# A change to a kernel

A Trainium2 kernel in Tile for eight cores. Each change is traced through the code before it is run; then its result is given, and at the end why.

## The kernel

This version passes the check below. Parts that the changes do not touch are left out, as marked.

~~~python
from concourse import bass, mybir
from concourse.kernels.custom_comms.mesh import (
    tile_mesh_allgather_device,
    tile_mesh_alltoall_device,
)
from concourse.masks import make_identity
A = ("core_a", "core_b", "hbm")
BF = mybir.dt.bfloat16
F32 = mybir.dt.float32
U32 = mybir.dt.uint32
I32 = mybir.dt.int32
SEED = float(0x5F3759DF - 0x400000)
ACT = mybir.ActivationFunctionType
OP = mybir.AluOpType
AX = mybir.AxisListType
G8 = [list(range(8))]
T = 112
D = 512
M = 375
KT = 125
I = 352
CAP = 64
BOUND = 4.0
ISH = 88
# ... lines 25 to 40 left out
def kernel(tc, ins, outs):
    nc = tc.nc
    V, S, P, TE = nc.vector, nc.scalar, nc.gpsimd, nc.tensor
    with tc.sbuf_pool(name="sb", bufs=1) as sb:
        def tl(shape, dt, name, tag=None, bufs=1):
            return sb.tile(shape, dt, name=name, tag=tag or name, bufs=bufs)
        n_ps = [0]
        cur = [None]
        def ptile(shape, dt, name, tag, bufs):
            n_ps[0] += 1
            return cur[0].tile(shape, dt, name=f"{name}_{n_ps[0]}", tag=tag, bufs=bufs)
        def pbig(shape, name):
            return ptile(shape, F32, name, "big", 2)
        def pmid(shape, dt, name):
            return ptile(shape, dt, name, "mid", 2)
        def psml(shape, dt, name):
            return ptile(shape, dt, name, "sml", 1)
        def pfil(shape, dt, name):
            return ptile(shape, dt, name, "fil", 1)
        n_st = [0]
        def st():
            n_st[0] += 1
            return f"s{n_st[0]}"
        n_ev = [0]
        def evac(out, in_, eng=None):
            if eng is None:
                eng = "v" if n_ev[0] % 2 == 0 else "s"
                n_ev[0] += 1
            if eng == "v":
                V.tensor_copy(out=out, in_=in_)
            else:
                S.copy(out=out, in_=in_)
        xb = tl([T, D], BF, "xb")
        nc.sync.dma_start(out=xb[:], in_=ins["x"][0])
        wqkv_n = []
        for i, k in enumerate(("Q", "K", "V")):
# ... lines 77 to 87 stand in the diff
        make_identity(nc, ident[:])
        mask = tl([T, T], BF, "mask")
        P.memset(mask[:], 0.0)
        P.affine_select(out=mask[:], in_=mask[:], compare_op=OP.is_ge, fill=NEG, base=0, pattern=[[-1, T]], channel_multiplier=1)
        warm = tl([128, 1], F32, "warm")
        P.memset(warm[:], 0.0)
        S.activation(out=warm[:], in_=warm[:], func=ACT.Exp)
# ... lines 95 to 122 stand in the diff
                V.bn_stats(out=st[:], in_=src)
                st = st[:]
            mv = tl([T, 2], F32, f"mv{name}")
            V.bn_aggr(out=mv[:], in_=st)
            rs = tl([T, 2], F32, f"rs{name}")
            V.tensor_scalar_add(out=rs[:, 0:1], in0=mv[:, 1:2], scalar1=1e-5)
            P.tensor_tensor(out=rs[:, 1:2], in0=rs[:, 0:1], in1=mhalf[:], op=OP.pow)
            xn = tl([T, D], BF, f"xn{name}")
            V.tensor_scalar(out=xn[:], in0=src, scalar1=mv[:, 0:1], scalar2=rs[:, 1:2], op0=OP.subtract, op1=OP.mult)
            return xn, mv
        def transpose_tokens(xn, name):
            pt = psml([128, 4, T], BF, f"pt{name}")
            for c in range(4):
                TE.transpose(pt[:, c, :], xn[:, c * 128:(c + 1) * 128], ident[0:T, 0:T])
# ... lines 137 to 139 left out
        with tc.psum_pool(name="ps1", bufs=1) as ps1:
            with tc.manual_schedule(engines={mybir.EngineType.PE}):
                cur[0] = ps1
                xn1, mv1 = layernorm(xb[:], "1")
                xt1 = transpose_tokens(xn1, "1")
# ... lines 145 to 150 stand in the diff
                wo_n = tl([128, 4, 256], BF, "won")
                late(wo_n[:], wo_n[0:1, 0, 0:1], ins["L0_attn_W_O"].rearrange("(c p) f -> p c f", p=128))
                sg_n = tl([ISH, 2, D], BF, "sgn")
                late(sg_n[:, 0, :], sg_n[0:1, 0, 0:1], ins["L0_ffn_shared_gate"][:, :])
                late(sg_n[:, 1, :], sg_n[0:1, 1, 0:1], ins["L0_ffn_shared_up"][:, :])
                sd_n = tl([128, 4, ISH], BF, "sdn")
# ... lines 157 to 179 stand in the diff
                V.bn_aggr(out=mvw[:], in_=stw[:])
                V.tensor_scalar(out=xw_n[:, 0, :], in0=xw_n[:, 0, :], scalar1=mvw[:, 0:1], scalar2=None, op0=OP.subtract)
                pt = psml([128, 3, 4, 64], BF, "ptx")
                for w in (1, 2, 0):
                    for c in range(4):
                        TE.transpose(pt[:, w, c, :], xw_n[:, w, c * 128:(c + 1) * 128], ident[0:64, 0:64])
                xw_s = tl([128, 768], BF, "xws")
                evac(xw_s[:], pt[:].rearrange("p w c j -> p (w c j)"), "s")
# ... lines 188 to 199 stand in the diff
                P.memset(vtok[:, :, :, 128:129], 1.0)
                zT = tl([128, 2, 8, T], BF, "zT")
                zr = tl([128, 2, 8, T], BF, "zr")
                negm = tl([T, 16], F32, "negm")
                def a_qk(h):
                    for w, dst, sc in ((wT[0], qT, 128.0**-0.5), (wT[1], kT, None)):
                        pp = pbig([128, 2, 512], "pqk")
                        for half in range(2):
                            for c in range(4):
                                TE.matmul(
                                    pp[:, half, 0:448].rearrange("p (b t) -> p b t", b=4),
                                    lhsT=w[:, c, h * 128:(h + 1) * 128],
                                    rhs=xnTv[:, half * 4:half * 4 + 4, c, :],
                                    start=c == 0,
                                    stop=c == 3,
                                )
                        o = dst[:, h, :].rearrange("p (a f) -> p a f", a=2)
                        if sc is not None:
                            S.mul(out=o, in_=pp[:, :, 0:448], mul=sc)
                        else:
                            evac(o, pp[:, :, 0:448], "v" if h == 0 else "s")
                def a_v():
                    for bp in range(2):
                        pp = pbig([T, 2, 512], "pv")
                        for j in range(4):
                            b = bp * 4 + j
                            for c in range(4):
                                TE.matmul(pp[:, j // 2, (j % 2) * 256:(j % 2) * 256 + 256], lhsT=xnTv[:, b, c, :], rhs=wT[2][:, c, :], start=c == 0, stop=c == 3)
                        evac(vtok[:, bp * 4:bp * 4 + 4, :, 0:128], pp[:].rearrange("p a (b h f) -> p (a b) h f", b=2, h=2), "s" if bp == 0 else "v")
# ... lines 229 to 251 stand in the diff
                def a_s3(g):
                    h = g // 2
                    pz = pbig([T, 2, 512], "pz")
# ... lines 255 to 264 stand in the diff
                    zn = zns[g]
                    pt = psml([128, 4, T], BF, "ptz")
# ... lines 267 to 272 stand in the diff
                    for f in range(2):
                        TE.transpose(pt[:, f, c * 128:(c + 1) * 128], wo_n[:, c, f * 128:(f + 1) * 128], ident[:])
                wo_s = tl([128, 2 * D], BF, "wos")
                evac(wo_s[:], pt[:].rearrange("p f d -> p (f d)"))
# ... lines 277 to 288 stand in the diff
                kTx = tl([128, 8, M], BF, "kTx")
                def kv_proj(k):
                    pp = pbig([KT, 2, 512], "pkv")
                    for w in range(2):
                        for c in range(4):
                            TE.matmul(pp[:, w, :].rearrange("p (r j) -> p r j", r=8), lhsT=cT[:, c, k, :], rhs=xwTv[:, :, 1 + w, c, :], start=c == 0, stop=c == 3)
                    kv = pp[:].rearrange("p w (h d t) -> p (w h) d t", h=16, t=2)
                    S.copy(out=kraw[:, k], in_=kv[:, :, :, 0])
                    evac(vaug[:, k, :, 0:16], kv[:, :, :, 1])
# ... lines 298 to 401 stand in the diff
                V.tensor_reduce(out=nok[:], in_=pc[:], axis=AX.X, op=OP.add)
                xbad = tl([1, 1], I32, "xbad")
                V.tensor_scalar(out=xbad[:], in0=nok[:], scalar1=256.0, scalar2=None, op0=OP.not_equal)
        with tc.psum_pool(name="ps2", bufs=1, reuse_waits="tile") as ps2:
            cur[0] = ps2
            x2 = tl([T, D], F32, "x2")
            st3 = tl([T, 2, 6], F32, "st3")
            def x_probs(kt_, q, bias, pe, u):
                pST = ptile([KT, 2, 512], F32, "xST", "xs", 2)
                for k in range(3):
                    for i2 in range(2):
                        i = 2 * u + i2
                        TE.matmul(pST[:, i2, k * T:(k + 1) * T], lhsT=kt_[32 * i:32 * i + 32, k * KT:(k + 1) * KT], rhs=q[32 * i:32 * i + 32, :], start=True, stop=True, tile_position=(32 * i, 0))
                S.activation(out=pe[:, 2 * u:2 * u + 2].rearrange("p i k t -> p i (k t)"), in_=pST[:, :, 0:3 * T], func=ACT.Exp, bias=bias)
            def x_values(va, pe):
                po = ptile([128, T], F32, "po", "po", 1)
# ... lines 418 to 424 left out
            def x_finish(n, pt):
                g0, g1 = PIECE[n]
                nh = 4 * (g1 - g0)
                ds_ = slice(g0 * 64, g1 * 64)
                p = pt[n][:, 0:g1 - g0, :].rearrange("p g (i d) -> p (g i) d", i=4)
                rc = tl([T, 24], F32, f"xrc{n}")
                V.reciprocal(out=rc[:, 0:nh], in_=p[:, :, 16])
                at = tl([T, 24, 16], F32, f"xat{n}")
                V.tensor_tensor(out=at[:, 0:nh, :], in0=p[:, :, 0:16], in1=rc[:, 0:nh].unsqueeze(2).to_broadcast([T, nh, 16]), op=OP.mult)
                V.tensor_tensor(out=x2[:, ds_], in0=x1[:, ds_], in1=at[:, 0:nh, :].rearrange("p h d -> p (h d)"), op=OP.add)
                V.bn_stats(out=st3[:, n, :], in_=x2[:, ds_])
            CH = ((0, 128), (128, 128), (256, 96))
            egT = tl([128, 2, 4, I], BF, "egT")
            def eg_trans(i, cp):
                pt = ptile([128, 2, 512], BF, "pte", "fil", 1)
                for cc in range(2):
# ... lines 441 to 454 stand in the diff
                def x_trans(g):
                    n = 0 if g < 6 else 1
# ... lines 457 to 462 stand in the diff
                    if g >= 2:
                        x_trans(g - 2)
# ... lines 465 to 485 stand in the diff
                with tc.For_i(0, 8) as g:
                    fq = tl([128, 1, T], BF, "fq")
                    nc.sync.dma_start(out=fq[:], in_=qTx[:, bass.ds(g, 1), :])
                    fk = tl([128, 1, M], BF, "fk")
                    nc.sync.dma_start(out=fk[:], in_=kTx[:, bass.ds(g, 1), :])
                    fv = tl([KT, 3, 4, 32], BF, "fv")
                    nc.sync.dma_start(out=fv[:], in_=vaug[:, :, bass.ds(g * 4, 4), :])
                    fp = tl([T, 4, 32], BF, "fp")
                    nc.sync.dma_start(out=fp[:], in_=qpad[:, bass.ds(g * 4, 4), :])
                    for u in range(2):
                        pS = ptile([T, 2, 512], F32, "xS", "xs", 2)
                        for i2 in range(2):
                            i = u * 2 + i2
                            TE.matmul(pS[:, i2, 0:M], lhsT=fq[32 * i:32 * i + 32, 0, :], rhs=fk[32 * i:32 * i + 32, 0, :], start=True, stop=True, tile_position=(32 * i, 0))
                        V.tensor_reduce(out=fp[:, 2 * u:2 * u + 2, 16:17], in_=pS[:, :, 0:M], axis=AX.X, op=OP.max, negate=True)
                    pq2 = ptile([128, T], BF, "ptq2", "fil", 1)
                    TE.transpose(pq2[:], fp[:].rearrange("p h d -> p (h d)"), ident[0:T, 0:T])
# ... lines 503 to 509 left out
                    frc = tl([T, 4], F32, "frc")
# ... lines 511 to 517 left out
        with tc.psum_pool(name="ps3", bufs=1, reuse_waits="tile") as ps3:
            cur[0] = ps3
            with tc.manual_schedule(engines={mybir.EngineType.PE}):
                xn3, _ = layernorm(x2[:], "3", st3[:].rearrange("p a f -> p (a f)"))
# ... lines 522 to 535 left out
                hsh = tl([ISH, 8, T], BF, "hsh")
                shg = {}
                def shared_up(q, js):
                    if q not in shg:
                        shg[q] = [pmid([ISH, 448], F32, "psg") for _ in range(2)]
                    for j in js:
                        r = q * 4 + j
                        for w in range(2):
                            for c in range(4):
                                TE.matmul(shg[q][w][:, j * T:(j + 1) * T], lhsT=sgTv[:, r, c, w, :], rhs=xt3[:, c, :], start=c == 0, stop=c == 3)
                def shared_act(q):
                    si = tl([ISH, 448], BF, f"ssi{q}")
                    S.activation(out=si[:], in_=shg[q][0][:], func=ACT.Silu)
                    V.tensor_tensor(out=hsh[:, q * 4:q * 4 + 4, :].rearrange("p r t -> p (r t)"), in0=shg[q][1][:], in1=si[:], op=OP.mult)
                nm = tl([T, 1], F32, "nm")
                V.tensor_scalar_mul(out=nm[:], in0=m8[:, 0:1], scalar1=-1.0)
                ex = tl([T, 8], F32, "ex")
                den = tl([T, 1], F32, "den")
                S.activation(out=ex[:], in_=m8[:], func=ACT.Exp, bias=nm[:], accum_out=den[:])
                shared_up(0, (0, 1))
# ... lines 556 to 562 stand in the diff
                V.tensor_tensor(out=put[:], in0=iotas[:].unsqueeze(1).to_broadcast([T, 8, CAP]), in1=slot[:].unsqueeze(2).to_broadcast([T, 8, CAP]), op=OP.is_equal)
                xs = tl([128, 8, 4, CAP], BF, "xs", tag="zr")
                for cp in range(2):
                    pd = pbig([128, 2, 512], "pd")
                    for cc in range(2):
                        c = cp * 2 + cc
                        TE.matmul(pd[:, cc, :], lhsT=xn3[:, c * 128:(c + 1) * 128], rhs=put[:].rearrange("p e s -> p (e s)"), start=True, stop=True)
                    for cc in range(2):
                        evac(xs[:, :, cp * 2 + cc, :], pd[:, cc, :].rearrange("p (e s) -> p e s", e=8), "v" if cc == 0 else "s")
                xr = tl([128, 8, 4 * CAP], BF, "xr", tag="zT")
                tile_mesh_alltoall_device(tc, xr[:], xs[:].rearrange("p e c s -> p e (c s)"), replica_groups=G8, stream=st())
                xrv = xr[:].rearrange("p r (c s) -> p r c s", c=4)
# ... lines 575 to 582 stand in the diff
                V.tensor_scalar_mul(out=pr[:], in0=ex[:, 0:2], scalar1=rd[:])
                s2 = tl([T, 1], F32, "s2")
                V.tensor_scalar(out=s2[:], in0=pr[:, 0:1], scalar1=pr[:, 1:2], scalar2=1e-20, op0=OP.add, op1=OP.add)
                rs2 = tl([T, 1], F32, "rs2")
                V.reciprocal(out=rs2[:], in_=s2[:])
# ... lines 588 to 592 left out
                V.tensor_scalar(out=c1[:], in0=iota8[:], scalar1=i8f[:, 1:2], scalar2=wts[:, 1:2], op0=OP.is_equal, op1=OP.mult)
                cmb = tl([T, 8], F32, "cmb")
                V.tensor_tensor(out=cmb[:], in0=c0[:], in1=c1[:], op=OP.add)
                putw = tl([T, 8, 2, CAP], BF, "putw", tag="vtok")
                for u in range(2):
                    V.tensor_tensor(out=putw[:, :, u, :], in0=put[:], in1=cmb[:].unsqueeze(2).to_broadcast([T, 8, CAP]), op=OP.mult)
                pt = psml([128, 8, T], BF, "ptw")
                for e in range(8):
                    TE.transpose(pt[:, e, :], putw[:, e].rearrange("p u s -> p (u s)"), ident[0:T, 0:T])
                gat = tl([128, 8, T], BF, "gat")
                evac(gat[:], pt[:], "s")
                over = tl([T, 8], BF, "over")
                V.tensor_scalar(out=over[:], in0=slot[:], scalar1=float(CAP), scalar2=None, op0=OP.is_gt)
                wov = tl([T, 8], F32, "wov")
                V.tensor_tensor(out=wov[:], in0=cmb[:], in1=over[:], op=OP.mult)
                po8 = pfil([1, 8], F32, "po8")
                TE.matmul(po8[:], lhsT=ones[0:T, :], rhs=over[:], start=True, stop=True)
                nov = tl([1, 1], F32, "nov")
# ... lines 611 to 620 stand in the diff
                    for w in range(2):
                        for c in range(4):
                            TE.matmul(pg[0:n, w, :].rearrange("p (r s) -> p r s", r=8), lhsT=egT[:, w, c, o:o + n], rhs=xrv[:, :, c, :], start=c == 0, stop=c == 3)
# ... lines 624 to 629 stand in the diff
                def down(c, ms):
                    for m in ms:
                        o, n = CH[m]
                        for r in range(8):
                            for dh in range(2):
                                d0 = c * 256 + dh * 128
                                TE.matmul(pys[c][64 * dh:64 * dh + 64, r, :], lhsT=hT[0:n, m, r * CAP:(r + 1) * CAP], rhs=edT[0:n, m, d0:d0 + 128], start=m == 0 and r % 4 == 0, stop=m == 2 and r % 4 == 3, tile_position=(0, 64 * dh))
                def send(c):
                    evac(y[:, c, 0:4, :], pys[c][:, 0:4, :], "v")
                    evac(y[:, c, 4:8, :], pys[c][:, 4:8, :], "s")
                    tile_mesh_alltoall_device(tc, yr[:, c], y[:, c], replica_groups=G8, stream=st())
# ... lines 641 to 699 left out
~~~

## The check

Each version is built for the chip and then run in the instruction-level simulator with its race detector on. The run must end, and the outputs must be finite and agree with the reference within bounds. A version can fail by a data race, a semaphore race, a deadlock, NaN or inf, wrong values, a read of memory that it has not written, or a refusal by the build. The simulator fills memory that was never written with NaN and refuses most reads of bytes that still belong to an earlier tile. Tile gives a tile its slot at its first write; tiles of one tag take their slots in the order in which the code first writes them, while other ready work may be reordered; a deadlock over slots is found when the kernel is built.

## Change 1, to the kernel above

~~~diff
--- before.py
+++ after.py
@@ -77,11 +77,11 @@
             w = tl([128, 2, D], BF, f"w{k}n")
             nc.scalar.dma_start(out=w[:], in_=ins[f"L0_attn_W_{k}"].rearrange("h p d -> p h d"))
             wqkv_n.append(w)
-        ctx_n = tl([KT, 3, D], BF, "ctxn")
-        nc.sync.dma_start(out=ctx_n[:], in_=ins["ctx_2048"][0].rearrange("(k p) d -> p k d", p=KT))
         xw_n = tl([64, 3, D], BF, "xwn")
         for i, k in enumerate(("q", "k", "v")):
             nc.sync.dma_start(out=xw_n[:, i, :], in_=ins[f"L0_xattn_W{k}"][:, :])
+        ctx_n = tl([KT, 3, D], BF, "ctxn")
+        nc.sync.dma_start(out=ctx_n[:], in_=ins["ctx_2048"][0].rearrange("(k p) d -> p k d", p=KT))
         mhalf = tl([T, 1], F32, "mhalf")
         P.memset(mhalf[:], -0.5)
         ident = tl([128, 128], BF, "ident")
@@ -95,28 +95,14 @@
         kpad = tl([KT, 3, 32, 32], BF, "kpad")
         V.memset(kpad[:].rearrange("p k h d -> p (k h d)").bitcast(F32), 0.0)
         V.memset(kpad[:, :, :, 16:17], 1.0)
-        qpad = tl([T, 32, 32], BF, "qpad")
-        P.memset(qpad[:].rearrange("p h d -> p (h d)").bitcast(F32), 0.0)
         vaug = tl([KT, 3, 32, 32], BF, "vaug")
         S.mul(out=vaug[:].rearrange("p k h d -> p (k h d)").bitcast(F32), in_=warm[0:KT, :].to_broadcast([KT, 1536]), mul=0.0)
-        P.memset(vaug[:, :, :, 16:17], 1.0)
-        tri = tl([T, T], BF, "tri")
-        P.memset(tri[:], 1.0)
-        P.affine_select(out=tri[:], in_=tri[:], compare_op=OP.is_ge, fill=0.0, base=0, pattern=[[1, T]], channel_multiplier=-1)
-        iotas = tl([T, CAP], F32, "iotas")
-        P.iota(iotas[:], pattern=[[1, CAP]], base=1, channel_multiplier=0, allow_small_or_imprecise_dtypes=True)
-        ones = tl([128, 1], BF, "ones")
-        P.memset(ones[:], 1.0)
-        nbound = tl([KT, 1], F32, "nbound")
-        P.memset(nbound[:], -BOUND)
-        iota8 = tl([T, 8], F32, "iota8")
-        P.iota(iota8[:], pattern=[[1, 8]], base=0, channel_multiplier=0, allow_small_or_imprecise_dtypes=True)
         def rsqrt(y, hx, tmp):
             V.tensor_scalar(out=y.bitcast(I32), in0=hx.bitcast(I32), scalar1=-0.5, scalar2=SEED, op0=OP.mult, op1=OP.add)
-            for _ in range(2):
-                V.tensor_tensor(out=tmp, in0=y, in1=y, op=OP.mult)
-                V.tensor_tensor(out=tmp, in0=tmp, in1=hx, op=OP.mult)
-                V.scalar_tensor_tensor(out=y, in0=tmp, scalar=1.5, in1=y, op0=OP.subtract, op1=OP.mult)
+            V.tensor_tensor(out=tmp, in0=y, in1=y, op=OP.mult)
+            V.tensor_tensor(out=tmp, in0=tmp, in1=hx, op=OP.mult)
+            V.scalar_tensor_tensor(out=tmp, in0=tmp, scalar=5.0 / 3.0, in1=tmp, op0=OP.subtract, op1=OP.mult)
+            V.scalar_tensor_tensor(out=y, in0=tmp, scalar=1.25, in1=y, op0=OP.add, op1=OP.mult)
         def layernorm(src, name, st=None):
             if st is None:
                 st = tl([T, 6], F32, f"st{name}")
@@ -145,6 +131,20 @@
                 xnT = tl([128, 8, 4 * T], BF, "xnT")
                 tile_mesh_allgather_device(tc, xnT[:], xt1[:].rearrange("p c t -> p (c t)"), "R p f -> S p R f", replica_groups=G8, stream=st())
                 xnTv = xnT[:].rearrange("p r (c t) -> p r c t", c=4)
+                qpad = tl([T, 32, 32], BF, "qpad")
+                P.memset(qpad[:].rearrange("p h d -> p (h d)").bitcast(F32), 0.0)
+                P.memset(vaug[:, :, :, 16:17], 1.0)
+                tri = tl([T, T], BF, "tri")
+                P.memset(tri[:], 1.0)
+                P.affine_select(out=tri[:], in_=tri[:], compare_op=OP.is_ge, fill=0.0, base=0, pattern=[[1, T]], channel_multiplier=-1)
+                iotas = tl([T, CAP], F32, "iotas")
+                P.iota(iotas[:], pattern=[[1, CAP]], base=1, channel_multiplier=0, allow_small_or_imprecise_dtypes=True)
+                ones = tl([128, 1], BF, "ones")
+                P.memset(ones[:], 1.0)
+                nbound = tl([KT, 1], F32, "nbound")
+                P.memset(nbound[:], -BOUND)
+                iota8 = tl([T, 8], F32, "iota8")
+                P.iota(iota8[:], pattern=[[1, 8]], base=0, channel_multiplier=0, allow_small_or_imprecise_dtypes=True)
                 def late(t, first, src):
                     P.tensor_copy(out=first, in_=xt1[0:1, 0, 0:1])
                     nc.sync.dma_start(out=t, in_=src)
@@ -157,23 +157,17 @@
                 late(sd_n[:], sd_n[0:1, 0, 0:1], ins["L0_ffn_shared_down"].rearrange("(c p) f -> p c f", p=128))
                 gw_n = tl([8, D], BF, "gwn")
                 late(gw_n[:], gw_n[0:1, 0:1], ins["L0_ffn_gate_w"][:, :])
-                eg_n = tl([128, 2, 3, D], BF, "egn")
-                me = nc.sync.partition_id()
-                for i, k in enumerate(("gate", "up")):
-                    w = ins[f"L0_ffn_expert_{k}"][bass.ds(me, 1), :, :]
-                    late(eg_n[:, i, 0:2, :], eg_n[0:1, i, 0, 0:1], w[:, 0:256, :].rearrange("e (c p) d -> p (e c) d", p=128))
-                    late(eg_n[0:96, i, 2, :], eg_n[0:1, i, 2, 0:1], w[:, 256:352, :].rearrange("e p d -> p (e d)"))
-                ed_n = tl([128, 4, I], BF, "edn")
-                late(ed_n[:], ed_n[0:1, 0, 0:1], ins["L0_ffn_expert_down"][bass.ds(me, 1), :, :].rearrange("e (c p) f -> p (e c) f", p=128))
                 wT = []
-                for i, k in enumerate(("Q", "K", "V")):
-                    pt = (psml if i == 1 else pfil)([128, 4, 256], BF, f"ptw{k}")
+                def w_trans(i):
+                    pt = (psml if i == 1 else pfil)([128, 4, 256], BF, "ptw")
                     for h in range(2):
                         for c in range(4):
                             TE.transpose(pt[:, c, h * 128:(h + 1) * 128], wqkv_n[i][:, h, c * 128:(c + 1) * 128], ident[:])
-                    w = tl([128, 4, 256], BF, f"w{k}T")
-                    evac(w[:], pt[:])
+                    w = tl([128, 4, 256], BF, f"w{i}T")
+                    evac(w[:], pt[:], "s" if i == 0 else "v")
                     wT.append(w)
+                w_trans(0)
+                w_trans(1)
                 stw = tl([64, 6], F32, "stw")
                 V.bn_stats(out=stw[:], in_=xw_n[:, 0, :])
                 mvw = tl([64, 2], F32, "mvw")
@@ -188,12 +182,6 @@
                 xwT = tl([128, 8, 768], BF, "xwT")
                 tile_mesh_allgather_device(tc, xwT[:], xw_s[:], "R p f -> S p R f", replica_groups=G8, stream=st())
                 xwTv = xwT[:].rearrange("p r (w c j) -> p r w c j", w=3, c=4)
-                cT = tl([128, 4, 3, KT], BF, "cT")
-                for k in range(3):
-                    pt = (psml if k == 1 else pfil)([128, 4, 128], BF, "ptc")
-                    for c in range(4):
-                        TE.transpose(pt[:, c, 0:KT], ctx_n[:, k, c * 128:(c + 1) * 128], ident[0:KT, 0:KT])
-                    evac(cT[:, :, k, :], pt[:, :, 0:KT])
                 qT = tl([128, 2, 8 * T], BF, "qT")
                 kT = tl([128, 2, 8 * T], BF, "kT")
                 vtok = tl([T, 8, 2, 129], BF, "vtok")
@@ -229,23 +217,14 @@
                 def sl(g, j):
                     a = (g % 2) * 4 + j
                     return slice(a * T, a * T + T)
-                lms, pes, zns = {}, {}, {}
-                def a_s1(g):
-                    h = g // 2
-                    pS = pmid([T, 4, T], F32, "pS")
-                    for j in range(4):
-                        TE.matmul(pS[:, j, :], lhsT=qT[:, h, sl(g, j)], rhs=kT[:, h, sl(g, j)], start=True, stop=False)
-                        TE.matmul(pS[:, j, :], lhsT=ident[0:T, 0:T], rhs=mask[:], start=False, stop=True)
-                    V.tensor_reduce(out=negm[:, g * 4:g * 4 + 4], in_=pS[:], axis=AX.X, op=OP.max, negate=True)
-                    lm = tl([T, 4, T], BF, f"lm{g}", tag="lm", bufs=2)
-                    V.tensor_tensor(out=lm[:], in0=mask[:].unsqueeze(1).to_broadcast([T, 4, T]), in1=negm[:, g * 4:g * 4 + 4].unsqueeze(2).to_broadcast([T, 4, T]), op=OP.add)
-                    lms[g] = lm
+                pes, zns = {}, {}
+                rcs = tl([T, 16], F32, "rcs")
                 def a_s2(g):
                     h = g // 2
                     pST = pmid([T, 4, T], F32, "pST")
                     for j in range(4):
                         TE.matmul(pST[:, j, :], lhsT=kT[:, h, sl(g, j)], rhs=qT[:, h, sl(g, j)], start=True, stop=False)
-                        TE.matmul(pST[:, j, :], lhsT=lms[g][:, j, :], rhs=ident[0:T, 0:T], start=False, stop=True)
+                        TE.matmul(pST[:, j, :], lhsT=mask[:], rhs=ident[0:T, 0:T], start=False, stop=True)
                     pe = tl([T, 4, T], BF, f"pe{g}", tag="pe", bufs=2)
                     S.activation(out=pe[:], in_=pST[:], func=ACT.Exp)
                     pes[g] = pe
@@ -255,10 +234,10 @@
                     for j in range(4):
                         TE.matmul(pz[:, j // 2, (j % 2) * 129:(j % 2) * 129 + 129], lhsT=pes[g][:, j, :], rhs=vtok[:, (g % 2) * 4 + j, h, :], start=True, stop=True)
                     pzv = pz[:, :, 0:258].rearrange("p a (b f) -> p a b f", b=2)
-                    rc = tl([T, 2, 2], F32, f"rc{g}", tag="rc", bufs=2)
-                    V.reciprocal(out=rc[:], in_=pzv[:, :, :, 128])
+                    rc = rcs[:, 4 * g:4 * g + 4].rearrange("p (a b) -> p a b", a=2)
+                    V.reciprocal(out=rc, in_=pzv[:, :, :, 128])
                     zn = tl([T, 2, 2, 128], BF, f"zn{g}", tag="zn", bufs=2)
-                    V.tensor_tensor(out=zn[:], in0=pzv[:, :, :, 0:128], in1=rc[:].unsqueeze(3).to_broadcast([T, 2, 2, 128]), op=OP.mult)
+                    V.tensor_tensor(out=zn[:], in0=pzv[:, :, :, 0:128], in1=rc.unsqueeze(3).to_broadcast([T, 2, 2, 128]), op=OP.mult)
                     zns[g] = zn
                 def a_s4(g):
                     h = g // 2
@@ -267,6 +246,52 @@
                     for j in range(4):
                         TE.transpose(pt[:, j, :], zn[:, j // 2, j % 2, :], ident[0:T, 0:T])
                     S.copy(out=zT[:, h, (g % 2) * 4:(g % 2) * 4 + 4, :], in_=pt[:])
+                def self_check(h):
+                    r = rcs[:, 8 * h:8 * h + 8]
+                    cl = tl([T, 8], F32, f"cl{h}")
+                    V.tensor_scalar(out=cl[:], in0=r, scalar1=1e-30, scalar2=1e20, op0=OP.max, op1=OP.min)
+                    ok = tl([T, 8], BF, f"ok{h}")
+                    V.tensor_tensor(out=ok[:], in0=cl[:], in1=r, op=OP.is_equal)
+                    pk = pfil([1, 8], F32, "pok")
+                    TE.matmul(pk[:], lhsT=ones[0:T, :], rhs=ok[:], start=True, stop=True)
+                    nk = tl([1, 1], F32, f"nk{h}")
+                    V.tensor_reduce(out=nk[:], in_=pk[:], axis=AX.X, op=OP.add)
+                    bad = tl([1, 1], I32, f"sbad{h}")
+                    V.tensor_scalar(out=bad[:], in0=nk[:], scalar1=8.0 * T, scalar2=None, op0=OP.not_equal)
+                    return bad
+                def self_exact(h, bad):
+                    bad_v = nc.values_load(bad[0:1, 0:1], min_val=0, max_val=1)
+                    with tc.If(bad_v > 0):
+                        with tc.For_i(0, 8) as b:
+                            fq = tl([128, 1, T], BF, f"sfq{h}", tag="sfq")
+                            nc.sync.dma_start(out=fq[:], in_=qT[:, h:h + 1, bass.ds(b * T, T)])
+                            fk = tl([128, 1, T], BF, f"sfk{h}", tag="sfk")
+                            nc.sync.dma_start(out=fk[:], in_=kT[:, h:h + 1, bass.ds(b * T, T)])
+                            fv = tl([T, 1, 129], BF, f"sfv{h}", tag="sfv")
+                            nc.sync.dma_start(out=fv[:], in_=vtok[:, bass.ds(b, 1), h, :])
+                            pS = pmid([T, T], F32, "fS")
+                            TE.matmul(pS[:], lhsT=fq[:, 0, :], rhs=fk[:, 0, :], start=True, stop=False)
+                            TE.matmul(pS[:], lhsT=ident[0:T, 0:T], rhs=mask[:], start=False, stop=True)
+                            ng = tl([T, 1], F32, f"sng{h}", tag="sng")
+                            V.tensor_reduce(out=ng[:], in_=pS[:], axis=AX.X, op=OP.max, negate=True)
+                            lm = tl([T, T], BF, f"slm{h}", tag="slm")
+                            V.tensor_scalar(out=lm[:], in0=mask[:], scalar1=ng[:], scalar2=None, op0=OP.add)
+                            pST = pmid([T, T], F32, "fST")
+                            TE.matmul(pST[:], lhsT=fk[:, 0, :], rhs=fq[:, 0, :], start=True, stop=False)
+                            TE.matmul(pST[:], lhsT=lm[:], rhs=ident[0:T, 0:T], start=False, stop=True)
+                            fpe = tl([T, T], BF, f"spe{h}", tag="spe")
+                            S.activation(out=fpe[:], in_=pST[:], func=ACT.Exp)
+                            pz = pmid([T, 129], F32, "fz")
+                            TE.matmul(pz[:], lhsT=fpe[:], rhs=fv[:, 0, :], start=True, stop=True)
+                            frc = tl([T, 1], F32, f"src{h}", tag="src")
+                            V.reciprocal(out=frc[:], in_=pz[:, 128:129])
+                            fz = tl([T, 128], BF, f"sfz{h}", tag="sfz")
+                            V.tensor_scalar(out=fz[:], in0=pz[:, 0:128], scalar1=frc[:], scalar2=None, op0=OP.mult)
+                            pt = psml([128, T], BF, "ftz")
+                            TE.transpose(pt[:], fz[:], ident[0:T, 0:T])
+                            fzt = tl([128, 1, T], BF, f"szt{h}", tag="szt")
+                            S.copy(out=fzt[:, 0, :], in_=pt[:])
+                            nc.sync.dma_start(out=zT[:, h, bass.ds(b, 1), :], in_=fzt[:])
                 a_qk(0)
                 pt = pfil([128, 2, D], BF, "pto")
                 for c in range(4):
@@ -277,12 +302,30 @@
                 woT = tl([128, 8, 2 * D], BF, "woT")
                 tile_mesh_allgather_device(tc, woT[:], wo_s[:], "R p f -> S p R f", replica_groups=G8, stream=st())
                 woTv = woT[:].rearrange("p r (f d) -> p r f d", f=2)
+                def late2(t, first, src):
+                    P.tensor_copy(out=first, in_=wo_s[0:1, 0:1])
+                    nc.sync.dma_start(out=t, in_=src)
+                eg_n = tl([128, 2, 3, D], BF, "egn")
+                me = nc.sync.partition_id()
+                for i, k in enumerate(("gate", "up")):
+                    w = ins[f"L0_ffn_expert_{k}"][bass.ds(me, 1), :, :]
+                    late2(eg_n[:, i, 0:2, :], eg_n[0:1, i, 0, 0:1], w[:, 0:256, :].rearrange("e (c p) d -> p (e c) d", p=128))
+                    late2(eg_n[0:96, i, 2, :], eg_n[0:1, i, 2, 0:1], w[:, 256:352, :].rearrange("e p d -> p (e d)"))
+                ed_n = tl([128, 4, I], BF, "edn")
+                late2(ed_n[:], ed_n[0:1, 0, 0:1], ins["L0_ffn_expert_down"][bass.ds(me, 1), :, :].rearrange("e (c p) f -> p (e c) f", p=128))
+                w_trans(2)
+                cT = tl([128, 4, 3, KT], BF, "cT")
+                for k in range(3):
+                    pt = (psml if k == 1 else pfil)([128, 4, 128], BF, "ptc")
+                    for c in range(4):
+                        TE.transpose(pt[:, c, 0:KT], ctx_n[:, k, c * 128:(c + 1) * 128], ident[0:KT, 0:KT])
+                    evac(cT[:, :, k, :], pt[:, :, 0:KT])
                 a_v()
-                a_s1(0)
-                a_s1(1)
-                a_qk(1)
                 a_s2(0)
                 a_s2(1)
+                a_qk(1)
+                a_s3(0)
+                a_s3(1)
                 kraw = tl([KT, 3, 32, 16], F32, "kraw")
                 ssk = tl([KT, 3, 32], F32, "ssk")
                 rk = tl([KT, 2, 96], F32, "rk")
@@ -298,104 +341,93 @@
                     sq = tl([KT, 32, 16], F32, f"sqk{k}", tag="sqk", bufs=2)
                     S.activation(out=sq[:], in_=kraw[:, k], func=ACT.Square)
                     V.tensor_reduce(out=ssk[:, k, :], in_=sq[:], axis=AX.X, op=OP.add)
+                sskf = ssk[:].rearrange("p k h -> p (k h)")
+                def k_norm(k0, k1):
+                    o = slice(k0 * 32, k1 * 32)
+                    V.tensor_scalar(out=sskf[:, o], in0=sskf[:, o], scalar1=16e-6, scalar2=0.5, op0=OP.add, op1=OP.mult)
+                    rsqrt(rk[:, 0, o], sskf[:, o], rk[:, 1, o])
+                    for k in range(k0, k1):
+                        V.scalar_tensor_tensor(out=kpad[:, k, :, 0:16], in0=kraw[:, k], scalar=1.5, in1=rk[:, 0, k * 32:k * 32 + 32].unsqueeze(2).to_broadcast([KT, 32, 16]), op0=OP.mult, op1=OP.mult)
+                def k_trans(k):
+                    pt = pfil([128, 8, 128], BF, "ptk")
+                    for g in range(8):
+                        TE.transpose(pt[:, g, 0:KT], kpad[:, k, 4 * g:4 * g + 4, :].rearrange("p h d -> p (h d)"), ident[0:KT, 0:KT])
+                    evac(kTx[:, :, k * KT:(k + 1) * KT], pt[:, :, 0:KT], "s")
+                a_s2(2)
+                a_s2(3)
                 kv_proj(0)
-                a_s3(0)
-                a_s3(1)
-                a_s1(2)
-                a_s1(3)
+                sbad0 = self_check(0)
                 a_s4(0)
                 a_s4(1)
+                kv_proj(1)
+            self_exact(0, sbad0)
+            with tc.manual_schedule(engines={mybir.EngineType.PE}):
                 tile_mesh_alltoall_device(tc, zr[:, 0], zT[:, 0], replica_groups=G8, stream=st())
-                kv_proj(1)
-                a_s2(2)
-                a_s2(3)
-                pt = pfil([128, 4, 2, ISH], BF, "ptsg")
-                for i in range(2):
-                    for c in range(4):
-                        TE.transpose(pt[:, c, i, :], sg_n[:, i, c * 128:(c + 1) * 128], ident[0:ISH, 0:ISH])
-                sg_s = tl([128, 4 * 2 * ISH], BF, "sgs")
-                evac(sg_s[:], pt[:].rearrange("p c w j -> p (c w j)"))
-                sgT = tl([128, 8, 4 * 2 * ISH], BF, "sgT")
-                tile_mesh_allgather_device(tc, sgT[:], sg_s[:], "R p f -> S p R f", replica_groups=G8, stream=st())
-                sgTv = sgT[:].rearrange("p r (c w j) -> p r c w j", c=4, w=2)
-                pt = pfil([ISH, D], BF, "ptsd")
-                for c in range(4):
-                    TE.transpose(pt[:, c * 128:(c + 1) * 128], sd_n[:, c, :], ident[:])
-                sd_s = tl([ISH, D], BF, "sds")
-                evac(sd_s[:], pt[:])
-                sdT = tl([ISH, 8, D], BF, "sdT")
-                tile_mesh_allgather_device(tc, sdT[:], sd_s[:], "R p f -> S p R f", replica_groups=G8, stream=st())
-                gwT = tl([128, 4, 8], BF, "gwT")
-                pt = pfil([128, 4, 8], BF, "ptg")
-                for c in range(4):
-                    TE.transpose(pt[:, c, :], gw_n[:, c * 128:(c + 1) * 128], ident[0:8, 0:8])
-                evac(gwT[:], pt[:])
                 a_s3(2)
                 a_s3(3)
+                k_norm(0, 2)
+                sbad1 = self_check(1)
                 kv_proj(2)
                 a_s4(2)
                 a_s4(3)
-                tile_mesh_alltoall_device(tc, zr[:, 1], zT[:, 1], replica_groups=G8, stream=st())
                 po = pmid([T, 512], F32, "po")
                 TE.matmul(po[:], lhsT=ident[0:T, 0:T], rhs=xb[:], start=True, stop=False)
                 def out_proj(h):
                     for r in range(8):
                         TE.matmul(po[:], lhsT=zr[:, h, r, :], rhs=woTv[:, r, h, :], start=False, stop=h == 1 and r == 7)
                 out_proj(0)
+            self_exact(1, sbad1)
+            with tc.manual_schedule(engines={mybir.EngineType.PE, mybir.EngineType.DVE}):
+                tile_mesh_alltoall_device(tc, zr[:, 1], zT[:, 1], replica_groups=G8, stream=st())
+                k_norm(2, 3)
+                k_trans(0)
+                k_trans(1)
                 out_proj(1)
                 nm1 = tl([T, 1], F32, "nm1")
                 V.tensor_scalar_mul(out=nm1[:], in0=mv1[:, 0:1], scalar1=-1.0)
-                x1b = tl([T, D], BF, "x1b")
-                S.activation(out=x1b[:], in_=po[:], func=ACT.Identity, bias=nm1[:])
                 st2 = tl([T, 6], F32, "st2")
                 V.bn_stats(out=st2[:], in_=po[:])
                 mv2 = tl([T, 2], F32, "mv2")
                 V.bn_aggr(out=mv2[:], in_=st2[:])
                 e2 = tl([T, 1], F32, "e2")
                 V.tensor_scalar(out=e2[:], in0=mv2[:, 1:2], scalar1=1e-5, scalar2=8e-6, op0=OP.add, op1=OP.mult)
+                x1b = tl([T, D], BF, "x1b")
+                S.activation(out=x1b[:], in_=po[:], func=ACT.Identity, bias=nm1[:])
                 xt2 = transpose_tokens(x1b, "2")
                 x1 = tl([T, D], F32, "x1")
                 S.copy(out=x1[:], in_=po[:])
-                sskf = ssk[:].rearrange("p k h -> p (k h)")
-                V.tensor_scalar(out=sskf, in0=sskf, scalar1=16e-6, scalar2=0.5, op0=OP.add, op1=OP.mult)
-                rsqrt(rk[:, 0, :], sskf, rk[:, 1, :])
+                pq = pmid([T, 512], F32, "pq")
+                for u in range(2):
+                    for c in range(4):
+                        TE.matmul(pq[:, u * 256:u * 256 + 256].rearrange("p (r j) -> p r j", r=4), lhsT=xt2[:, c, :], rhs=xwTv[:, 4 * u:4 * u + 4, 0, c, :], start=c == 0, stop=c == 3)
+                k_trans(2)
+                sq = tl([T, 32, 16], F32, "sqq")
+                pqv = pq[:].rearrange("p (h d) -> p h d", h=32)
+                ssq = tl([T, 32], F32, "ssq")
+                rq = tl([T, 32], F32, "rq")
+                rqt = tl([T, 32], F32, "rqt")
+                qTx = tl([128, 8, T], BF, "qTx")
+                pt = psml([128, 8, T], BF, "ptq")
+                for u in range(2):
+                    hs = slice(16 * u, 16 * u + 16)
+                    S.activation(out=sq[:, hs], in_=pqv[:, hs], func=ACT.Square)
+                    V.tensor_reduce(out=ssq[:, hs], in_=sq[:, hs], axis=AX.X, op=OP.add)
+                V.tensor_scalar(out=ssq[:], in0=ssq[:], scalar1=0.5, scalar2=e2[:], op0=OP.mult, op1=OP.add)
+                rsqrt(rq[:], ssq[:], rqt[:])
+                for u in range(2):
+                    hs = slice(16 * u, 16 * u + 16)
+                    V.scalar_tensor_tensor(out=qpad[:, hs, 0:16], in0=pqv[:, hs], scalar=6.0, in1=rq[:, hs].unsqueeze(2).to_broadcast([T, 16, 16]), op0=OP.mult, op1=OP.mult)
+                    for g in range(4 * u, 4 * u + 4):
+                        TE.transpose(pt[:, g, :], qpad[:, 4 * g:4 * g + 4, :].rearrange("p h d -> p (h d)"), ident[0:T, 0:T])
+                    S.copy(out=qTx[:, 4 * u:4 * u + 4, :], in_=pt[:, 4 * u:4 * u + 4, :])
                 chk = tl([128, 2], F32, "chk")
                 V.memset(chk[:], 0.0)
-                V.tensor_tensor(out=rk[:, 1, :], in0=rk[:, 0, :], in1=rk[:, 0, :], op=OP.mult)
-                V.tensor_tensor(out=rk[:, 1, :], in0=rk[:, 1, :], in1=sskf, op=OP.mult)
-                V.tensor_reduce(out=chk[0:KT, 0:1], in_=rk[:, 1, :], axis=AX.X, op=OP.max)
-                def k_trans(k):
-                    V.tensor_tensor(out=kpad[:, k, :, 0:16], in0=kraw[:, k], in1=rk[:, 0, k * 32:k * 32 + 32].unsqueeze(2).to_broadcast([KT, 32, 16]), op=OP.mult)
-                    pt = pfil([128, 8, 128], BF, "ptk")
-                    for g in range(8):
-                        TE.transpose(pt[:, g, 0:KT], kpad[:, k, 4 * g:4 * g + 4, :].rearrange("p h d -> p (h d)"), ident[0:KT, 0:KT])
-                    evac(kTx[:, :, k * KT:(k + 1) * KT], pt[:, :, 0:KT])
-                k_trans(0)
-                pq = pmid([T, 512], F32, "pq")
-                for c in range(4):
-                    TE.matmul(pq[:].rearrange("p (r j) -> p r j", r=8), lhsT=xt2[:, c, :], rhs=xwTv[:, :, 0, c, :], start=c == 0, stop=c == 3)
-                sq = tl([T, 32, 16], F32, "sqq")
-                pqv = pq[:].rearrange("p (h d) -> p h d", h=32)
-                S.activation(out=sq[:], in_=pqv, func=ACT.Square)
-                ssq = tl([T, 32], F32, "ssq")
-                V.tensor_reduce(out=ssq[:], in_=sq[:], axis=AX.X, op=OP.add)
-                rq = tl([T, 32], F32, "rq")
-                rqt = tl([T, 32], F32, "rqt")
-                V.tensor_scalar(out=ssq[:], in0=ssq[:], scalar1=0.5, scalar2=e2[:], op0=OP.mult, op1=OP.add)
-                rsqrt(rq[:], ssq[:], rqt[:])
-                V.scalar_tensor_tensor(out=qpad[:, :, 0:16], in0=pqv, scalar=4.0, in1=rq[:].unsqueeze(2).to_broadcast([T, 32, 16]), op0=OP.mult, op1=OP.mult)
-                k_trans(1)
-                k_trans(2)
-                qTx = tl([128, 8, T], BF, "qTx")
-                pt = psml([128, 8, T], BF, "ptq")
-                for g in range(8):
-                    TE.transpose(pt[:, g, :], qpad[:, 4 * g:4 * g + 4, :].rearrange("p h d -> p (h d)"), ident[0:T, 0:T])
-                S.copy(out=qTx[:], in_=pt[:])
-                V.tensor_tensor(out=rqt[:], in0=rq[:], in1=rq[:], op=OP.mult)
-                V.tensor_tensor(out=rqt[:], in0=rqt[:], in1=ssq[:], op=OP.mult)
-                V.tensor_reduce(out=chk[0:T, 1:2], in_=rqt[:], axis=AX.X, op=OP.max)
+                for y, hx, tmp, o in ((rk[:, 0, :], sskf, rk[:, 1, :], chk[0:KT, 0:1]), (rq[:], ssq[:], rqt[:], chk[0:T, 1:2])):
+                    V.tensor_tensor(out=tmp, in0=y, in1=y, op=OP.mult)
+                    V.tensor_tensor(out=tmp, in0=tmp, in1=hx, op=OP.mult)
+                    V.tensor_reduce(out=o, in_=tmp, axis=AX.X, op=OP.max)
                 chk2 = tl([128, 2], BF, "chk2")
-                V.tensor_scalar(out=chk2[:], in0=chk[:], scalar1=0.51, scalar2=None, op0=OP.is_le)
+                V.tensor_scalar(out=chk2[:], in0=chk[:], scalar1=0.51 / 2.25, scalar2=None, op0=OP.is_le)
                 pc = pfil([1, 2], F32, "pc")
                 TE.matmul(pc[:], lhsT=ones[:], rhs=chk2[:], start=True, stop=True)
                 nok = tl([1, 1], F32, "nok")
@@ -441,14 +473,38 @@
                     c = cp * 2 + cc
                     for m, (o, n) in enumerate(CH):
                         TE.transpose(pt[:, cc, o:o + n], eg_n[0:n, i, m, c * 128:(c + 1) * 128], ident[0:n, 0:n])
-                evac(egT[:, i, cp * 2:cp * 2 + 2, :], pt[:, :, 0:I], "s")
+                evac(egT[:, i, cp * 2:cp * 2 + 2, :], pt[:, :, 0:I], "v")
             edT = tl([128, 3, D], BF, "edT")
             def ed_trans(m):
                 o, n = CH[m]
                 pt = ptile([128, D], BF, "pted", "fil", 1)
                 for c in range(4):
                     TE.transpose(pt[0:n, c * 128:(c + 1) * 128], ed_n[:, c, o:o + n], ident[:])
-                evac(edT[0:n, m, :], pt[0:n, :], "s")
+                evac(edT[0:n, m, :], pt[0:n, :], "v")
+            sgT = tl([128, 8, 4 * 2 * ISH], BF, "sgT")
+            sgTv = sgT[:].rearrange("p r (c w j) -> p r c w j", c=4, w=2)
+            sdT = tl([ISH, 8, D], BF, "sdT")
+            gwT = tl([128, 4, 8], BF, "gwT")
+            def sg_gather():
+                pt = ptile([128, 4, 2, ISH], BF, "ptsg", "fil", 1)
+                for i in range(2):
+                    for c in range(4):
+                        TE.transpose(pt[:, c, i, :], sg_n[:, i, c * 128:(c + 1) * 128], ident[0:ISH, 0:ISH])
+                sg_s = tl([128, 4 * 2 * ISH], BF, "sgs")
+                evac(sg_s[:], pt[:].rearrange("p c w j -> p (c w j)"), "v")
+                tile_mesh_allgather_device(tc, sgT[:], sg_s[:], "R p f -> S p R f", replica_groups=G8, stream=st())
+            def sd_gather():
+                pt = ptile([ISH, D], BF, "ptsd", "fil", 1)
+                for c in range(4):
+                    TE.transpose(pt[:, c * 128:(c + 1) * 128], sd_n[:, c, :], ident[:])
+                sd_s = tl([ISH, D], BF, "sds")
+                evac(sd_s[:], pt[:], "v")
+                tile_mesh_allgather_device(tc, sdT[:], sd_s[:], "R p f -> S p R f", replica_groups=G8, stream=st())
+            def gw_trans():
+                pt = ptile([128, 4, 8], BF, "ptg", "fil", 1)
+                for c in range(4):
+                    TE.transpose(pt[:, c, :], gw_n[:, c * 128:(c + 1) * 128], ident[0:8, 0:8])
+                evac(gwT[:], pt[:], "v")
             ptx = [ptile([T, 6, 128], BF, "ptx", "ptx", 2) for _ in PIECE]
             with tc.manual_schedule(engines={mybir.EngineType.PE}):
                 pes, obs = [], []
@@ -457,6 +513,9 @@
                     TE.transpose(ptx[n][:, g - PIECE[n][0], :], obs[g][:], ident[:])
                     if g == 5:
                         x_finish(0, ptx)
+                fill = [sg_gather, sd_gather, gw_trans]
+                fill += [lambda i=i, cp=cp: eg_trans(i, cp) for i in range(2) for cp in range(2)]
+                fill += [lambda m=m: ed_trans(m) for m in range(3)]
                 for g in range(8):
                     pes.append(tl([KT, 4, 3, T], BF, f"xpe{g}", tag="xpe", bufs=3))
                     x_probs(kTx[:, g, :], qTx[:, g, :], nbound[:], pes[g], 0)
@@ -465,21 +524,18 @@
                     x_probs(kTx[:, g, :], qTx[:, g, :], nbound[:], pes[g], 1)
                     if g >= 1:
                         obs.append(x_values(vaug[:, :, 4 * g - 4:4 * g, :], pes[g - 1]))
+                    for _ in range((1, 1, 2, 1, 1, 1, 2, 1)[g]):
+                        fill.pop(0)()
                 x_trans(6)
                 obs.append(x_values(vaug[:, :, 28:32, :], pes[7]))
                 pw = ptile([128, 512], F32, "pwarm", "po", 1)
                 def warm_pe(first=False, last=False):
                     TE.matmul(pw[:], lhsT=ident[:], rhs=eg_n[:, 0, 0, :], start=first, stop=last)
-                eg_trans(0, 0)
+                warm_pe(first=True)
                 x_trans(7)
                 x_finish(1, ptx)
-                warm_pe(first=True)
-                eg_trans(0, 1)
-                warm_pe()
-                eg_trans(1, 0)
-                warm_pe()
-                eg_trans(1, 1)
-                warm_pe(last=True)
+                for i in range(7):
+                    warm_pe(last=i == 6)
             xbad_v = nc.values_load(xbad[0:1, 0:1], min_val=0, max_val=1)
             with tc.If(xbad_v > 0):
                 att = tl([T, 32, 16], F32, "att", tag="kraw")
@@ -556,7 +612,6 @@
                 pp = pfil([T, 8], F32, "ppos")
                 TE.matmul(pp[:], lhsT=tri[:], rhs=sel[:], start=True, stop=True)
                 shared_up(0, (2, 3))
-                ed_trans(0)
                 slot = tl([T, 8], F32, "slot")
                 V.tensor_tensor(out=slot[:], in0=pp[:], in1=sel[:], op=OP.mult)
                 put = tl([T, 8, CAP], BF, "put")
@@ -575,8 +630,6 @@
                 shared_act(0)
                 shared_up(1, range(4))
                 shared_act(1)
-                ed_trans(1)
-                ed_trans(2)
                 rd = tl([T, 1], F32, "rd")
                 V.reciprocal(out=rd[:], in_=den[:])
                 pr = tl([T, 2], F32, "pr")
@@ -611,10 +664,6 @@
                 V.tensor_reduce(out=nov[:], in_=po8[:], axis=AX.X, op=OP.add)
                 novi = tl([1, 1], I32, "novi")
                 V.tensor_scalar(out=novi[:], in0=nov[:], scalar1=0.5, scalar2=None, op0=OP.is_gt)
-                psd = pmid([T, D], F32, "psd")
-                for r in range(8):
-                    TE.matmul(psd[:], lhsT=hsh[:, r, :], rhs=sdT[:, r, :], start=r == 0, stop=r == 7)
-                V.tensor_tensor(out=x2[:], in0=x2[:], in1=psd[:], op=OP.add)
                 hT = tl([128, 3, 8 * CAP], BF, "hT", tag="cT")
                 for m, (o, n) in enumerate(CH):
                     pg = pbig([128, 2, 512], "peg")
@@ -624,6 +673,11 @@
                     si = tl([128, 512], BF, f"esi{m}", tag="esi", bufs=2)
                     S.activation(out=si[0:n, :], in_=pg[0:n, 0, :], func=ACT.Silu)
                     V.tensor_tensor(out=hT[0:n, m, :], in0=pg[0:n, 1, :], in1=si[0:n, :], op=OP.mult)
+                    if m == 1:
+                        psd = pmid([T, D], F32, "psd")
+                        for r in range(8):
+                            TE.matmul(psd[:], lhsT=hsh[:, r, :], rhs=sdT[:, r, :], start=r == 0, stop=r == 7)
+                        V.tensor_tensor(out=x2[:], in0=x2[:], in1=psd[:], op=OP.add)
                 y = tl([128, 2, 8, 128], BF, "y", tag="qT")
                 yr = tl([128, 2, 8, 128], BF, "yr", tag="kT")
                 pys = [pbig([128, 8, 128], "py") for _ in range(2)]
~~~

### Trace

1. The hunks in order.
 - Load order: `xw_n` before `ctx_n`, both on the sync queue.
 - Constants `qpad`, the `vaug` ones column, `tri`, `iotas`, `ones`, `nbound` and `iota8` move behind the xnT gather. `rsqrt` becomes one third-order step.
 - Expert loads move from `late` to `late2`. `w_trans` replaces the weight loop. `cT` moves.
 - `a_s1` and the `lm` tiles go, `mask` goes straight into `pST`, and `rcs` [T,16] replaces `rc`.
 - New `self_check` (tag `fil`) and `self_exact` (tags `mid`, `sml`, If plus loop over 8).
 - Call order changes, with the PE block split in three and the last also manual on DVE. `k_norm` is split off, and the `pq`/`ptq` work is halved.
 - The sg, sd and gw work and all expert transposes move into ps2 as `fill`. `warm_pe` is reordered and `psd` moves under `m == 1`.

2. Moved constants. All of these follow the new memsets in program order. `vaug[:, :, :, 16:17]` is set after the `S.mul` that zeroes `vaug` and before `kv_proj`, which writes columns 0:16 only. Tile tracks those as WAW. Closed.

3. `rsqrt`. With hx = x/2 and t = y²·hx near 0.5, the new lines give y·(t² − 5t/3 + 1.25). At t = 0.5 the factor is 0.25 − 0.8333 + 1.25 = 0.6667, so is the result a third too small? The users supply 1.5: `scalar=1.5` for `kpad`, and `scalar=6.0` = 4.0 × 1.5 for `qpad`. Times 1.5 the polynomial is 1.875 − 2.5t + 1.5t², the third-order step. A seed off by about 3.4% leaves about 1e-4. The old steps flipped the sign twice and the new one never does. The check quantity becomes 0.5/2.25 = 0.2222 against `0.51 / 2.25` = 0.2267. Closed.

4. `k_norm`. The first call covers columns 0:64 and k 0,1, after `kv_proj(0)` and `kv_proj(1)`. The second covers 64:96, after `kv_proj(2)`. Each column of `ssk` is scaled once. The later loop reads `rk[:, 0, :]` and `sskf` whole, all 96 written. `kpad` keeps its 1.0 in column 16, since only 0:16 is written. `k_trans` comes after the matching `k_norm` each time.

5. Attention mask. `lhsT=mask[:], rhs=ident` adds mask transposed. `affine_select` keeps 0 where p − f ≥ 0, so mask[q,k] is 0 for k ≤ q, and its transpose is right for pST[k,q]. Dropping the maximum cancels in z divided by the sum column (`vtok` column 128 is 1.0). An overflowing sum gives reciprocal 0, which the clamp turns to 1e-30, so `is_equal` fails. A sum of zero gives inf, clamped to 1e20, also unequal. NaN is not equal to itself in the usual comparison. The count is 8 columns × 112 = 896 = `8.0 * T`, exact in fp32. `rcs[:, 8h:8h+8]` is written by a_s3(2h) and a_s3(2h+1), both earlier. The size of the input scores is not printed. The fallback is meant for large ones.

6. `self_exact` shapes. `fq` [128,1,112] from `qT[:, h:h+1, ds(b*T,T)]`; `fv` [112,1,129] from `vtok`; `fzt` [128,1,112] into `zT[:, h, ds(b,1), :]`. The column order of `qT` is b·T, as `sl` has it: g%2·4+j. The matmuls repeat the old exact formula. Each VectorE operation here takes at most one PSUM tensor input. `fzt`'s DMA precedes `tile_mesh_alltoall_device(tc, zr[:, h], zT[:, h])`, which now follows the If. Closed.

7. PSUM slots in ps1: big 2×2 banks, mid 2, sml 1, fil 1, eight in all. Does `po`, open in `mid` across `self_exact(1)`, starve the loop? `po` holds one slot. `fS` is released by the negated max, then `fST` by the exp, then `fz` by its two reads, so one slot serves them in first-write order. Each is a separate bank from `po`, so their `first_mm` clears do not touch `po`'s has_written bits; the Trainium skill's PSUM page limits the clear to the bank written. `out_proj(1)` then adds as intended. In `self_exact(0)`, `pST` for g = 2,3 have their exp before the If and are released. `ftz` follows `ptz`, which a_s4 has copied out.

8. Rings outside. `pe` bufs 2: pe2 needs a_s3(0), and a_s3(0), a_s3(1) precede a_s2(2). `zn` bufs 2: a_s4(0), a_s4(1) precede a_s3(2). `fil` runs ptw, pto, ptw, ptc, ptc, pok, pok, ptk and so on, each read before the next write. `wT[2]` is appended by `w_trans(2)` before `a_v`. `wT[0]` and `wT[1]` are there for `a_qk(0)`. No cycle.

9. Third block, PE and DVE both in code order. DVE: `k_norm(2,3)`, `nm1`, bn_stats on `po`, e2, then the `ssq` work. PE: k_trans(0), k_trans(1), out_proj(1), the xt2 transposes, pq, k_trans(2), the ptq transposes. k_norm(0,2) is already issued; k_norm(2,3) needs only kv_proj(2) from the block before; pq needs xt2, whose evacuation precedes the `ssq` lines. `po` and `pq` fill the two mid slots. No crossing wait. The evacuation lines in `transpose_tokens` are left out, but its single call sits between e2 and pq, before any DVE wait on pq.

10. `pq` halves: `u*256` with 4 ranks of 64. The second `start` clears the bank's bits after the first half has finished all four c, and data stays. `ptq` halves: PE writes columns 4..7 while ACT copies 0..3 of one bank. Is that a collision? They are one tile, and Tile serialises two engines in one bank of a tensor. T = 112 is even, so each 2-byte transpose pair is an aligned word. `qTx` halves cover 0:4 and 4:8.

11. `late2`: `wo_s[0:1, 0:1]` into a [1,1] cell, and the DMA then waits by WAW. `wo_s` is written before. `eg_n` is complete for the rows `CH` uses (128,128,96), and `warm_pe` reads chunk 0 only.

12. `fill`: 3 + 4 + 3 = 10 entries, pops 1+1+2+1+1+1+2+1 = 10, so all run. ps2 banks: xs 4, po 1, fil 1, ptx 2 = 8. `ptsg` is 1408 bytes, `ptsd` 1024. `sgT`, `sdT`, `gwT`, `egT`, `edT` are all produced before ps3 reads them. Collectives are issued in the same order on every core and none sits in an If. `pw` takes the `po` slot after po 7 has been evacuated, which x_trans(7) needs anyway, so starting it first blocks nothing.

13. `psd` under `m == 1`: shared_act(1) has released the two `psg`, `hsh` and `sdT` are whole, and `x2` gets its add before the unseen tail. SBUF: `lm` gave 2 × 896 bytes back, about what the `s*` fallback tiles take.

14. No fault was found. The riskiest new access is the fallback in `self_exact(1)` using `pmid` while `po` stays open; it closes on `mid` having two banks and on fS, fST and fz being released in turn. What remains open is builder behaviour for an If amid in-flight gathers, where the unchanged `tc.If(xbad_v > 0)` has the same form. The forecast is a pass.

Verdict before the run: it passes the check (chance of passing: 77 in 100).

### Result

The version deadlocked.

~~~text
concourse.bass_interp.DeadlockException: Deadlock detected!
Tile yr_1526 (needed by I-1597, InstRemoteDMABroadcastHostgenTriggerAnt from custom_comms/mesh.py::135) is waiting for a slot of tag 'kT' of pool 'sb' (bufs=1); all of that tag's slots are held by kT_239.
Tile fin_1775 (needed by I-1797, InstRemoteDMABroadcastHostgenTriggerAnt from custom_comms/mesh.py::135) is waiting for a slot of tag 'xwT' of pool 'sb' (bufs=1); all of that tag's slots are held by xwT_230.
Tile xr_1390 (needed by I-1393, InstRemoteDMABroadcastHostgenTriggerAnt from custom_comms/mesh.py::135) is waiting for a slot of tag 'zT' of pool 'sb' (bufs=1); all of that tag's slots are held by zT_242.
Tile fS_38_669 (needed by I-650, BassTileConditionalBlock from kernel.py::264) is waiting for a slot of tag 'mid' of pool 'ps1' (bufs=2); only 1 of that tag's slots is held (by po_37_625), but this control-flow block can't start until as many are free as its body uses.
If the tiles on a line above must be live at the same time, raise bufs= for their tag or give some of them another tag.
Core 0, ins I-699, InstRemoteDMABroadcastHostgenTriggerAnt from custom_comms/mesh.py::144 deadlocked waiting for instruction I-691, InstDMACopy from kernel.py::294 to complete in instruction I-699
Core 0, ins I-700, InstRemoteWaitInc from custom_comms/mesh.py::156 deadlocked waiting for instruction I-699, InstRemoteDMABroadcastHostgenTriggerAnt from custom_comms/mesh.py::144 to complete in instruction I-700
Core 0, ins I-728, InstMatmult from kernel.py::377 deadlocked waiting for instruction I-700, InstRemoteWaitInc from custom_comms/mesh.py::156 to complete in instruction I-728
Core 0, ins I-729, InstMatmult from kernel.py::377 deadlocked waiting for instruction I-700, InstRemoteWaitInc from custom_comms/mesh.py::156 to complete in instruction I-729
Core 0, ins I-729, InstMatmult from kernel.py::377 deadlocked waiting for instruction I-728, InstMatmult from kernel.py::377 to start in instruction I-729
[cut]
~~~

## Trying a fix

The fourth line of the message is the root: `fS_38_669`, needed by the conditional block I-650, waits on tag `mid` (bufs=2), of which `po_37_625` holds one slot. `po` is opened before `self_exact(1, sbad1)` and read after it. The block starts only when all the `mid` slots its body uses are free. Its body has three `pmid` calls, `fS`, `fST` and `fz`, on a tag with `bufs=2`: two `mid` slots. `po` is finished only by `out_proj(1)`, which needs the alltoall behind the block, so the wait closes. The `kT`, `xwT` and `zT` lines, I-691 and I-699 follow from it; the list is cut. The fallback needs a tag whose slots can all be free when the block starts. `big` has no tile open across either call, and using it keeps `out_proj(0)` early.

~~~diff
--- before.py
+++ after.py
@@ -270,5 +270,5 @@
                             fv = tl([T, 1, 129], BF, f"sfv{h}", tag="sfv")
                             nc.sync.dma_start(out=fv[:], in_=vtok[:, bass.ds(b, 1), h, :])
-                            pS = pmid([T, T], F32, "fS")
+                            pS = pbig([T, T], "fS")
                             TE.matmul(pS[:], lhsT=fq[:, 0, :], rhs=fk[:, 0, :], start=True, stop=False)
                             TE.matmul(pS[:], lhsT=ident[0:T, 0:T], rhs=mask[:], start=False, stop=True)
@@ -277,10 +277,10 @@
                             lm = tl([T, T], BF, f"slm{h}", tag="slm")
                             V.tensor_scalar(out=lm[:], in0=mask[:], scalar1=ng[:], scalar2=None, op0=OP.add)
-                            pST = pmid([T, T], F32, "fST")
+                            pST = pbig([T, T], "fST")
                             TE.matmul(pST[:], lhsT=fk[:, 0, :], rhs=fq[:, 0, :], start=True, stop=False)
                             TE.matmul(pST[:], lhsT=lm[:], rhs=ident[0:T, 0:T], start=False, stop=True)
                             fpe = tl([T, T], BF, f"spe{h}", tag="spe")
                             S.activation(out=fpe[:], in_=pST[:], func=ACT.Exp)
-                            pz = pmid([T, 129], F32, "fz")
+                            pz = pbig([T, 129], "fz")
                             TE.matmul(pz[:], lhsT=fpe[:], rhs=fv[:, 0, :], start=True, stop=True)
                             frc = tl([T, 1], F32, f"src{h}", tag="src")
~~~

Every `pkv` and `pz` before either conditional is read out by instructions that do not depend on it, so both `big` slots come free while `po` keeps its `mid` slot. No printed line opens a `big` tile in `ps1` after the second block, and PSUM stays at eight banks. The remaining risk is a second fault hidden by the deadlock, such as a race around the conditionals and the collectives in flight, or SBUF space and accuracy; a pass is likelier. Chance of passing: 80 in 100.

The patched version passed the check.

The run confirms that both fallback blocks can be scheduled, the second of them with `po` open, and that the outputs pass; the patched version was not run on a chip. It cures the fault: each block now needs free `big` slots in place of `mid` slots, so it waits for the earlier `big` tiles to be read out, and those reads do not depend on it. Nothing of the change is given up. The result does not show whether either fallback body was entered, so its arithmetic is not proven. No second place to mend shows in the printed code.

## Why change 1 failed

The rule comes from the message: a control-flow block "can't start until as many are free as its body uses". Slots are therefore counted at the entry of `tc.If`, for its body as a whole, and an open tile such as `po`, which its body does not use, lowers that count. When the count falls short and the open tile's own release depends on data that the block writes, the wait cannot end.

Before the change no control-flow block stood in the printed part of `ps1`, so an open `po` could delay a later `mid` tile but could not keep a block from starting.

On a chip. The build stops while the instructions are being ordered, so no program exists and nothing reaches a chip.

The trace in hindsight. Step 7 asked the right question and closed it wrongly: "released by the negated max, then `fST` by the exp, then `fz` by its two reads, so one slot serves them in first-write order". It assumed that slots inside an If are handed out tile by tile, as in straight code, and that each tile would be gone before the next was written. `tc.If(bad_v > 0)` is scheduled as one discrete unit, and three `pmid` calls on a tag with `bufs=2`, beside an open `po`, pointed to the shortage. The code also showed that `po` could not close first: `out_proj(1)` reads `zr[:, 1]`, sent from the `zT[:, 1]` that the block writes.

Step 14 repeated the closure and leaned on `tc.If(xbad_v > 0)`. That block's printed two-buffer tag is `xs`, and each `pST` of `x_probs` is read by its own Exp, with no accumulator carried across. `self_exact(0)` was likewise safe, because `po` was not yet written.

To carry over. When a change puts a control-flow block such as `tc.If` between the first write and the last use of an open tile, check that each tag in which its body opens tiles has all the slots those tiles use (at most `bufs`) free at entry, rather than one at a time. Check also whether the open tile's release depends on what the block writes.
